# A change to a kernel

A Trainium2 kernel in Tile. Each change is traced through the code before it is run; then its result is given, and at the end why.

## The inputs

The reference program's inputs, by name, type and shape:

~~~text
x: float32 [8, 256, 256]
ctx_1024: float32 [8, 120, 256]
L0_attn_Wq: float32 [256, 1024]
L0_attn_Wk: float32 [256, 1024]
L0_attn_Wv: float32 [256, 1024]
L0_attn_Wo: float32 [1024, 256]
L0_attn_bo: float32 [256]
L0_xattn_Wq: float32 [256, 256]
L0_xattn_Wk: float32 [256, 256]
L0_xattn_Wv: float32 [256, 256]
L0_xattn_gru_wih: float32 [768, 256]
L0_xattn_gru_whh: float32 [768, 256]
L0_xattn_gru_bih: float32 [768]
L0_xattn_gru_bhh: float32 [768]
L0_xattn_slot_norm_w: float32 [256]
L0_xattn_input_norm_w: float32 [256]
L0_ffn_gate_w: float32 [256, 8]
L0_ffn_gate_b: float32 [8]
L0_ffn_sh_w1: float32 [256, 1024]
L0_ffn_sh_b1: float32 [1024]
L0_ffn_sh_w2: float32 [1024, 256]
L0_ffn_sh_b2: float32 [256]
L0_ffn_ew1: float32 [8, 256, 1024]
L0_ffn_eb1: float32 [8, 1024]
L0_ffn_ew2: float32 [8, 1024, 256]
L0_ffn_eb2: float32 [8, 256]
~~~

## The kernel

This version passes the check below.

~~~python
from contextlib import ExitStack
import concourse.bass as bass
import concourse.tile as tile
from concourse import mybir
from concourse.bass import ds, ts
from concourse.masks import make_identity
from concourse._compat import with_exitstack
F32 = mybir.dt.float32
AF = mybir.ActivationFunctionType
ALU = mybir.AluOpType
AX = mybir.AxisListType
B, S, D = 8, 256, 256
NT = B * S
MC = 120
H, HD = 16, 64
NE, FF = 8, 1024
P = 128
DC = D // P
BLK = 512
NBLK = NT // BLK
NSUB = BLK // P
BPB = BLK // S
NPAIR = H // 2
FC = FF // P
ITERS = 3
LN_EPS = 1e-5
RMS_EPS = 1e-6
ATT_EPS = 1e-6
TOPK_EPS = 1e-9
NEG = -1e9
@with_exitstack
def decoder_kernel(
    ctx: ExitStack,
    tc: tile.TileContext,
    x: bass.AP,
    cx: bass.AP,
    wq: bass.AP,
    wk: bass.AP,
    wv: bass.AP,
    wo: bass.AP,
    xwq: bass.AP,
    xwk: bass.AP,
    xwv: bass.AP,
    wihT: bass.AP,
    whhT: bass.AP,
    gate_w: bass.AP,
    sh_w1: bass.AP,
    sh_w2: bass.AP,
    ew1: bass.AP,
    ew2: bass.AP,
    vecs: bass.AP,
    rows: bass.AP,
    b2: bass.AP,
    out: bass.AP,
):
    nc = tc.nc
    const = ctx.enter_context(tc.tile_pool(name="const", bufs=1))
    act = ctx.enter_context(tc.tile_pool(name="act", bufs=1))
    stat = ctx.enter_context(tc.tile_pool(name="stat", bufs=4))
    wff = ctx.enter_context(tc.tile_pool(name="wff", bufs=2))
    ps_big = ctx.enter_context(tc.tile_pool(name="ps_big", bufs=2, space=bass.MemoryType.PSUM))
    ps_bk = ctx.enter_context(tc.tile_pool(name="ps_bk", bufs=4, space=bass.MemoryType.PSUM))
    def big(name):
        return ps_big.tile([P, 2, 512], F32, tag="big", name=name)
    def bank(name):
        return ps_bk.tile([P, 512], F32, tag="bk", name=name)
    flip = [0]
    def evac(dst, src):
        flip[0] ^= 1
        if flip[0]:
            nc.vector.tensor_copy(dst, src)
        else:
            nc.scalar.copy(dst, src)
    X = [act.tile([P, NSUB, D], F32, tag=f"X{i}", name=f"X{i}") for i in range(NBLK)]
    XT = [act.tile([P, DC, BLK], F32, tag=f"XT{i}", name=f"XT{i}") for i in range(NBLK)]
    def load_x(i):
        nc.sync.dma_start(X[i], x[ts(i, BLK), :].rearrange("(n p) d -> p n d", p=P))
    ident = const.tile([P, P], F32, name="ident")
    make_identity(nc, ident)
    ones = const.tile([P, P], F32, name="ones")
    nc.vector.memset(ones, 1.0)
    eps_ln = const.tile([P, 1], F32, name="eps_ln")
    nc.vector.memset(eps_ln, LN_EPS)
    eps_rms = const.tile([P, 1], F32, name="eps_rms")
    nc.vector.memset(eps_rms, RMS_EPS)
    mask = const.tile([P, 384], F32, name="mask")
    nc.vector.memset(mask, 0.0)
    for c0 in (0, 256):
        nc.gpsimd.affine_select(
            out=mask[:, c0 : c0 + P],
            in_=mask[:, c0 : c0 + P],
            compare_op=ALU.is_ge,
            fill=NEG,
            base=0,
            pattern=[[-1, P]],
            channel_multiplier=1,
        )
    rank = const.tile([P, NE], F32, name="rank")
    nc.gpsimd.iota(
        rank, pattern=[[-1, NE]], base=NE, channel_multiplier=0, allow_small_or_imprecise_dtypes=True
    )
    load_x(0)
    vec_sb = const.tile([P, vecs.shape[1]], F32, name="vec_sb")
    row_sb = const.tile([1, rows.shape[1]], F32, name="row_sb")
    b2_sb = const.tile([NE + 1, D], F32, name="b2_sb")
    gate_sb = const.tile([P, DC, NE], F32, name="gate_sb")
    b1c = vec_sb[:, 0 : (NE + 1) * FC].rearrange("p (e c) -> p e c", c=FC)
    v0 = (NE + 1) * FC
    bih = vec_sb[:, v0 : v0 + 6]
    bhh = vec_sb[:, v0 + 6 : v0 + 12]
    w_slot = vec_sb[:, v0 + 12 : v0 + 14]
    w_inp = vec_sb[:, v0 + 14 : v0 + 16]
    bo_row = row_sb[:, 0:D]
    gb_row = row_sb[:, D : D + NE]
    xwq_sb = const.tile([P, DC, D], F32, name="xwq_sb")
    xwk_sb = const.tile([P, DC, D], F32, name="xwk_sb")
    xwv_sb = const.tile([P, DC, D], F32, name="xwv_sb")
    wih_sb = const.tile([P, DC, 3 * D], F32, name="wih_sb")
    whh_sb = const.tile([P, DC, 3 * D], F32, name="whh_sb")
    def load_stage2():
        for t, w in ((xwk_sb, xwk), (xwq_sb, xwq), (xwv_sb, xwv), (wih_sb, wihT), (whh_sb, whhT), (gate_sb, gate_w)):
            nc.sync.dma_start(t, w.rearrange("(c p) o -> p c o", p=P))
        nc.sync.dma_start(b2_sb, b2)
    def load_expert(e):
        w1, w2 = (sh_w1, sh_w2) if e == NE else (ew1[e], ew2[e])
        w1_sb = wff.tile([P, DC, FF], F32, tag="w1", name=f"w1_{e}")
        w2_sb = wff.tile([P, FC, D], F32, tag="w2", name=f"w2_{e}")
        nc.sync.dma_start(w1_sb, w1.rearrange("(c p) f -> p c f", p=P))
        nc.sync.dma_start(w2_sb, w2.rearrange("(c p) d -> p c d", p=P))
        return w1_sb, w2_sb
    def to_feature_major(i):
        for dc in range(DC):
            pt = bank(f"xt_{i}_{dc}")
            for n in range(NSUB):
                nc.tensor.transpose(pt[:, ts(n, P)], X[i][:, n, ts(dc, P)], ident)
            evac(XT[i][:, dc, :], pt)
    def layernorm(i):
        mv = stat.tile([P, NSUB, 2], F32, tag="mv", name="mv")
        for n in range(NSUB):
            st = stat.tile([P, 6], F32, tag="bnst", name="bnst")
            nc.vector.bn_stats(st, X[i][:, n, :])
            nc.vector.bn_aggr(mv[:, n, :], st)
        rstd = stat.tile([P, NSUB], F32, tag="rstd", name="rstd")
        nc.scalar.activation(rstd, mv[:, :, 1], AF.Sqrt, bias=eps_ln)
        nc.vector.reciprocal(rstd, rstd)
        for n in range(NSUB):
            nc.vector.tensor_scalar(
                X[i][:, n, :], X[i][:, n, :], mv[:, n, 0:1], rstd[:, n : n + 1], ALU.subtract, ALU.mult
            )
    with (
        tc.tile_pool(name="a1", bufs=1) as a1,
        tc.tile_pool(name="a2", bufs=2) as a2,
        tc.tile_pool(name="a4", bufs=4) as a4,
    ):
        wq_sb = a1.tile([P, DC, H * HD], F32, name="wq_sb")
        wk_sb = a1.tile([P, DC, H * HD], F32, name="wk_sb")
        wv_sb = a1.tile([P, DC, H * HD], F32, name="wv_sb")
        wo_sb = a1.tile([P, NPAIR, D], F32, name="wo_sb")
        for t, w in ((wv_sb, wv), (wq_sb, wq), (wk_sb, wk), (wo_sb, wo)):
            nc.sync.dma_start(t, w.rearrange("(c p) o -> p c o", p=P))
        nc.sync.dma_start(row_sb, rows)
        for i in range(1, NBLK):
            load_x(i)
        nc.sync.dma_start(vec_sb, vecs)
        load_stage2()
        for i in range(NBLK):
            to_feature_major(i)
            V = []
            for bi in range(BPB):
                v = a2.tile([P, 2, H * HD], F32, tag="v", name=f"v_{i}_{bi}", bufs=3)
                for j in range(2):
                    pv = big(f"pv_{i}_{bi}_{j}")
                    for hf in range(2):
                        for dc in range(DC):
                            nc.tensor.matmul(
                                pv[:, hf, :],
                                XT[i][:, dc, ts(2 * bi + j, P)],
                                wv_sb[:, dc, ts(hf, 512)],
                                start=dc == 0,
                                stop=dc == DC - 1,
                            )
                    evac(v[:, j, :], pv.rearrange("p a b -> p (a b)"))
                V.append(v)
            OT = [a2.tile([P, NPAIR, S], F32, tag="ot", name=f"ot_{i}_{bi}") for bi in range(BPB)]
            for qd in range(H // 4):
                qT = a2.tile([P, 2, BLK], F32, tag="qT", name=f"qT_{i}_{qd}")
                kT = a2.tile([P, 2, BLK], F32, tag="kT", name=f"kT_{i}_{qd}")
                for t, w in ((qT, wq_sb), (kT, wk_sb)):
                    pq = big(f"pq_{i}_{qd}")
                    for pr in range(2):
                        for dc in range(DC):
                            nc.tensor.matmul(
                                pq[:, pr, :],
                                w[:, dc, ts(2 * qd + pr, P)],
                                XT[i][:, dc, :],
                                start=dc == 0,
                                stop=dc == DC - 1,
                            )
                    if t is qT:
                        nc.scalar.mul(t, pq, HD**-0.5)
                    else:
                        nc.vector.tensor_copy(t, pq)
                for bi in range(BPB):
                    t0 = bi * S
                    sc = a2.tile([P, 4, 384], F32, tag="sc", name=f"sc_{i}_{qd}_{bi}", bufs=3)
                    for pr in range(2):
                        pp = big(f"pp_{i}_{qd}_{bi}_{pr}")
                        for hh in range(2):
                            r = slice(hh * HD, (hh + 1) * HD)
                            nc.tensor.matmul(
                                pp[:, hh, 0:P],
                                qT[r, pr, ds(t0, P)],
                                kT[r, pr, ds(t0, P)],
                                start=True,
                                stop=True,
                            )
                            nc.tensor.matmul(
                                pp[:, hh, P:384],
                                qT[r, pr, ds(t0 + P, P)],
                                kT[r, pr, ds(t0, S)],
                                start=True,
                                stop=True,
                            )
                        nc.vector.tensor_tensor(
                            sc[:, ts(pr, 2), :],
                            pp[:, :, 0:384],
                            mask.unsqueeze(1).to_broadcast([P, 2, 384]),
                            ALU.add,
                        )
                    seg = (slice(0, P), slice(P, 384))
                    nmax = stat.tile([P, 2, 4], F32, tag="nmax", name="nmax")
                    sums = stat.tile([P, 2, 4], F32, tag="sums", name="sums")
                    for t in range(2):
                        nc.vector.tensor_reduce(nmax[:, t, :], sc[:, :, seg[t]], AX.X, ALU.max, negate=True)
                    for h in range(4):
                        for t in range(2):
                            nc.scalar.activation(
                                sc[:, h, seg[t]],
                                sc[:, h, seg[t]],
                                AF.Exp,
                                bias=nmax[:, t, h : h + 1],
                                accum_out=sums[:, t, h : h + 1],
                            )
                    nc.vector.reciprocal(sums, sums)
                    for t in range(2):
                        w = seg[t].stop - seg[t].start
                        nc.gpsimd.tensor_tensor(
                            sc[:, :, seg[t]],
                            sc[:, :, seg[t]],
                            sums[:, t, :].unsqueeze(2).to_broadcast([P, 4, w]),
                            ALU.mult,
                        )
                    po = bank(f"po_{i}_{qd}_{bi}").rearrange("p (a b) -> p a b", b=S)
                    for h in range(4):
                        pt = bank(f"pt_{i}_{qd}_{bi}_{h}")
                        for c in range(3):
                            nc.tensor.transpose(pt[:, ts(c, P)], sc[:, h, ts(c, P)], ident)
                        pT = a4.tile([P, 384], F32, tag="pT", name="pT")
                        evac(pT, pt[:, 0:384])
                        r = slice((h % 2) * HD, (h % 2 + 1) * HD)
                        hc = ts(4 * qd + h, HD)
                        nc.tensor.matmul(
                            po[r, h // 2, 0:S], V[bi][:, 0, hc], pT[:, 0:S], start=True, stop=False
                        )
                        nc.tensor.matmul(
                            po[r, h // 2, P:S], V[bi][:, 1, hc], pT[:, S:384], start=False, stop=True
                        )
                    evac(OT[bi][:, ts(qd, 2), :], po)
            for n2 in range(NSUB // 2):
                py = bank(f"py_{i}_{n2}").rearrange("p (a b) -> p a b", b=D)
                for a in range(2):
                    for pr in range(NPAIR):
                        nc.tensor.matmul(
                            py[:, a, :], OT[n2][:, pr, ts(a, P)], wo_sb[:, pr, :], start=pr == 0, stop=False
                        )
                    nc.tensor.matmul(py[:, a, :], ones[0:1, :], bo_row, start=False, stop=True)
                nc.vector.tensor_tensor(X[i][:, ts(n2, 2), :], py, X[i][:, ts(n2, 2), :], ALU.add)
            layernorm(i)
            to_feature_major(i)
    experts = {NE: load_expert(NE), 0: load_expert(0)}
    with tc.tile_pool(name="b1", bufs=1) as b1, tc.tile_pool(name="b2", bufs=2) as b2p:
        M = b1.tile([P, DC, B, MC], F32, name="M")
        G = b1.tile([MC, B, 3 * D], F32, name="G")
        brz = b1.tile([P, 4], F32, name="brz")
        nc.vector.tensor_tensor(brz, bih[:, 0:4], bhh[:, 0:4], ALU.add)
        with tc.tile_pool(name="bp", bufs=1) as bp:
            c_sb = bp.tile([MC, B, D], F32, name="c_sb")
            nc.sync.dma_start(c_sb, cx.rearrange("b m d -> m b d"))
            csq = bp.tile([MC, B, D], F32, name="csq")
            nc.gpsimd.tensor_tensor(csq, c_sb, c_sb, ALU.mult)
            cr = bp.tile([MC, B], F32, name="cr")
            nc.vector.tensor_reduce(cr, csq, AX.X, ALU.add)
            nc.scalar.activation(cr, cr, AF.Sqrt, bias=eps_rms[:MC], scale=1.0 / D)
            nc.vector.reciprocal(cr, cr)
            nc.gpsimd.tensor_tensor(c_sb, c_sb, cr.unsqueeze(2).to_broadcast([MC, B, D]), ALU.mult)
            pnT = bp.tile([P, DC, B, MC], F32, name="pnT")
            for dc in range(DC):
                for hf in range(2):
                    pt = bank(f"pn_{dc}_{hf}")
                    for k in range(4):
                        nc.tensor.transpose(
                            pt[:, ds(k * MC, MC)], c_sb[:, 4 * hf + k, ts(dc, P)], ident[:MC, :MC]
                        )
                    nc.vector.tensor_scalar(
                        pnT[:, dc, ts(hf, 4), :].rearrange("p b m -> p (b m)"),
                        pt[:, 0 : 4 * MC],
                        w_inp[:, dc : dc + 1],
                        None,
                        ALU.mult,
                    )
            AT = bp.tile([P, DC, D], F32, name="AT")
            C = bp.tile([P, DC, 3 * D], F32, name="C")
            for d in range(DC):
                pa = bank(f"pa_{d}")
                for o in range(DC):
                    nc.tensor.matmul(
                        pa[:, 0:D], xwk_sb[:, o, ts(d, P)], xwq_sb[:, o, :], start=o == 0, stop=o == DC - 1
                    )
                evac(AT[:, d, :], pa[:, 0:D])
                pc = big(f"pc_{d}")
                for hf in range(2):
                    for o in range(DC):
                        nc.tensor.matmul(
                            pc[:, hf, 0:384],
                            xwv_sb[:, o, ts(d, P)],
                            wih_sb[:, o, ts(hf, 384)],
                            start=o == 0,
                            stop=o == DC - 1,
                        )
                evac(C[:, d, :].rearrange("p (a b) -> p a b", a=2), pc[:, :, 0:384])
            for d in range(DC):
                for hf in range(2):
                    pm = bank(f"pm_{d}_{hf}")
                    for o in range(DC):
                        nc.tensor.matmul(
                            pm[:, 0 : 4 * MC],
                            AT[:, o, ts(d, P)],
                            pnT[:, o, ts(hf, 4), :].rearrange("p b m -> p (b m)"),
                            start=o == 0,
                            stop=o == DC - 1,
                        )
                    nc.vector.tensor_scalar(
                        M[:, d, ts(hf, 4), :].rearrange("p b m -> p (b m)"),
                        pm[:, 0 : 4 * MC],
                        w_slot[:, d : d + 1],
                        D**-0.5,
                        ALU.mult,
                        ALU.mult,
                    )
            for b in range(B):
                pg = big(f"pg_{b}")
                for hf in range(2):
                    for o in range(DC):
                        nc.tensor.matmul(
                            pg[:MC, hf, 0:384],
                            pnT[:, o, b, :],
                            C[:, o, ts(hf, 384)],
                            start=o == 0,
                            stop=o == DC - 1,
                        )
                evac(G[:, b, :].rearrange("p (a c) -> p a c", a=2), pg[:MC, :, 0:384])
        def attend(it, i):
            sq = b2p.tile([P, DC, BLK], F32, tag="sq", name=f"sq_{it}_{i}")
            nc.gpsimd.tensor_tensor(sq, XT[i], XT[i], ALU.mult)
            pr = bank(f"pr_{it}_{i}")
            for dc in range(DC):
                nc.tensor.matmul(pr[:MC, :], ones[:, :MC], sq[:, dc, :], start=dc == 0, stop=dc == DC - 1)
            rr = b2p.tile([MC, BLK], F32, tag="rr", name=f"rr_{it}_{i}")
            nc.scalar.activation(rr, pr[:MC, :], AF.Sqrt, bias=eps_rms[:MC], scale=1.0 / D)
            nc.vector.reciprocal(rr, rr)
            pz = bank(f"pz_{it}_{i}")
            for bi in range(BPB):
                for dc in range(DC):
                    nc.tensor.matmul(
                        pz[:MC, ts(bi, S)],
                        M[:, dc, BPB * i + bi, :],
                        XT[i][:, dc, ts(bi, S)],
                        start=dc == 0,
                        stop=dc == DC - 1,
                    )
            at = b2p.tile([MC, BPB, S], F32, tag="at", name=f"at_{it}_{i}", bufs=4)
            atf = at.rearrange("p a b -> p (a b)")
            nc.vector.tensor_tensor(atf, pz[:MC, :], rr, ALU.mult)
            nm = stat.tile([MC, BPB], F32, tag="nm", name="nm")
            sm = stat.tile([MC, BPB], F32, tag="sm", name="sm")
            nc.vector.tensor_reduce(nm, at, AX.X, ALU.max, negate=True)
            for bi in range(BPB):
                nc.scalar.activation(
                    at[:, bi, :], at[:, bi, :], AF.Exp, bias=nm[:, bi : bi + 1], accum_out=sm[:, bi : bi + 1]
                )
            nc.vector.reciprocal(sm, sm)
            nc.gpsimd.tensor_tensor(at, at, sm.unsqueeze(2).to_broadcast([MC, BPB, S]), ALU.mult)
            pd = bank(f"pd_{it}_{i}")
            nc.tensor.matmul(pd[:MC, :], ones[:MC, :MC], atf, start=True, stop=True)
            den = b2p.tile([MC, BLK], F32, tag="rr", name=f"den_{it}_{i}")
            nc.vector.tensor_scalar(den, pd[:MC, :], ATT_EPS, None, ALU.add)
            nc.vector.reciprocal(den, den)
            nc.vector.tensor_tensor(atf, atf, den, ALU.mult)
            return at
        def gru(it, i, at):
            sT = XT[i]
            def gate(g, hidden, given):
                pg = big(f"gate_{it}_{i}_{g}")
                for oc in range(DC):
                    o = ts(DC * g + oc, P)
                    if hidden:
                        for dc in range(DC):
                            nc.tensor.matmul(
                                pg[:, oc, :],
                                whh_sb[:, dc, o],
                                sT[:, dc, :],
                                start=dc == 0,
                                stop=not given and dc == DC - 1,
                            )
                    if given:
                        for bi in range(BPB):
                            nc.tensor.matmul(
                                pg[:, oc, ts(bi, S)],
                                G[:, BPB * i + bi, o],
                                at[:, bi, :],
                                start=not hidden,
                                stop=not hidden or bi == BPB - 1,
                            )
                return pg
            def tmp(tag):
                return b2p.tile([P, DC, BLK], F32, tag=tag, name=f"{tag}_{it}_{i}")
            r, z, n = tmp("r"), tmp("z"), tmp("n")
            p_r = gate(0, True, True)
            for oc in range(DC):
                nc.scalar.activation(r[:, oc, :], p_r[:, oc, :], AF.Sigmoid, bias=brz[:, oc : oc + 1])
            p_h = gate(2, True, False)
            for oc in range(DC):
                nc.vector.scalar_tensor_tensor(
                    n[:, oc, :], p_h[:, oc, :], bhh[:, 4 + oc : 5 + oc], r[:, oc, :], ALU.add, ALU.mult
                )
            p_x = gate(2, False, True)
            nc.vector.tensor_tensor(n, p_x, n, ALU.add)
            p_z = gate(1, True, True)
            for oc in range(DC):
                nc.scalar.activation(z[:, oc, :], p_z[:, oc, :], AF.Sigmoid, bias=brz[:, 2 + oc : 3 + oc])
            for oc in range(DC):
                nc.scalar.activation(n[:, oc, :], n[:, oc, :], AF.Tanh, bias=bih[:, 4 + oc : 5 + oc])
            nc.gpsimd.tensor_tensor(r, sT, n, ALU.subtract)
            nc.gpsimd.tensor_tensor(r, r, z, ALU.mult)
            nc.vector.tensor_tensor(sT, r, n, ALU.add)
        for it in range(ITERS):
            ats = [attend(it, i) for i in range(NBLK)]
            for i in range(NBLK):
                gru(it, i, ats[i])
        for i in range(NBLK):
            for n2 in range(NSUB // 2):
                pt = bank(f"st_{i}_{n2}").rearrange("p (a b) -> p a b", b=D)
                for a in range(2):
                    for dc in range(DC):
                        nc.tensor.transpose(
                            pt[:, a, ts(dc, P)], XT[i][:, dc, ts(2 * n2 + a, P)], ident
                        )
                nc.vector.tensor_tensor(X[i][:, ts(n2, 2), :], pt, X[i][:, ts(n2, 2), :], ALU.add)
            layernorm(i)
            to_feature_major(i)
    with tc.tile_pool(name="f1", bufs=1) as f1, tc.tile_pool(name="f2", bufs=2) as f2:
        W = []
        WT = []
        def route(i):
            shape = [P, NSUB, NE]
            def t(name):
                return f2.tile(shape, F32, tag=name, name=f"{name}_{i}")
            def s(name):
                return f2.tile([P, NSUB], F32, tag=name, name=f"{name}_{i}")
            def wide(a):
                return a.unsqueeze(2).to_broadcast(shape)
            def tt(o, a, b, op):
                nc.vector.tensor_tensor(o, a, b, op)
            pl = bank(f"pl_{i}")[:, 0 : NSUB * NE].rearrange("p (n e) -> p n e", e=NE)
            for n in range(NSUB):
                for dc in range(DC):
                    nc.tensor.matmul(
                        pl[:, n, :], XT[i][:, dc, ts(n, P)], gate_sb[:, dc, :], start=dc == 0, stop=False
                    )
                nc.tensor.matmul(pl[:, n, :], ones[0:1, :], gb_row, start=False, stop=True)
            pb, mx, sm = t("pb"), s("mx"), s("sm")
            nc.vector.tensor_reduce(mx, pl, AX.X, ALU.max)
            tt(pb, pl, wide(mx), ALU.subtract)
            nc.scalar.activation(pb, pb, AF.Exp)
            nc.vector.tensor_reduce(sm, pb, AX.X, ALU.add)
            nc.vector.reciprocal(sm, sm)
            tt(pb, pb, wide(sm), ALU.mult)
            rankb = rank.unsqueeze(1).to_broadcast(shape)
            def best(src, k):
                top, first, hot = s(f"top{k}"), s(f"first{k}"), t(f"hot{k}")
                nc.vector.tensor_reduce(top, src, AX.X, ALU.max)
                tt(hot, src, wide(top), ALU.is_equal)
                tt(hot, hot, rankb, ALU.mult)
                nc.vector.tensor_reduce(first, hot, AX.X, ALU.max)
                tt(hot, hot, wide(first), ALU.is_equal)
                return top, hot
            top1, hot1 = best(pb, 1)
            rest = t("rest")
            nc.vector.scalar_tensor_tensor(rest, hot1, -2.0, pb, ALU.mult, ALU.add)
            top2, hot2 = best(rest, 2)
            den = s("den")
            tt(den, top1, top2, ALU.add)
            nc.vector.tensor_scalar(den, den, TOPK_EPS, None, ALU.add)
            nc.vector.reciprocal(den, den)
            tt(hot1, hot1, hot2, ALU.add)
            tt(hot1, hot1, pb, ALU.mult)
            w = f1.tile([P, NSUB, NE + 1], F32, tag=f"w{i}", name=f"w{i}")
            nc.vector.memset(w, 1.0)
            tt(w[:, :, 0:NE], hot1, wide(den), ALU.mult)
            pw = bank(f"pw_{i}")
            for n in range(NSUB):
                nc.tensor.matmul(pw[: NE + 1, ts(n, P)], w[:, n, :], ident, start=True, stop=True)
            wT = f1.tile([NE + 1, BLK], F32, tag=f"wT{i}", name=f"wT{i}")
            nc.vector.tensor_copy(wT, pw[: NE + 1, :])
            W.append(w)
            WT.append(wT)
        def up(e, i):
            w1_sb = experts[e][0]
            hT = f2.tile([P, FC, BLK], F32, tag="hT", name=f"hT_{e}_{i}")
            for c2 in range(FC // 2):
                ph = big(f"ph_{e}_{i}_{c2}")
                for a in range(2):
                    c = 2 * c2 + a
                    for dc in range(DC):
                        nc.tensor.matmul(
                            ph[:, a, :],
                            w1_sb[:, dc, ts(c, P)],
                            XT[i][:, dc, :],
                            start=dc == 0,
                            stop=dc == DC - 1,
                        )
                    nc.scalar.activation(
                        hT[:, c, :], ph[:, a, :], AF.Gelu_apprx_tanh, bias=b1c[:, e, c : c + 1]
                    )
            return hT
        def down(e, i, hT):
            w2_sb = experts[e][1]
            for n2 in range(NSUB // 2):
                po = bank(f"pf_{e}_{i}_{n2}").rearrange("p (a b) -> p a b", b=D)
                for a in range(2):
                    n = 2 * n2 + a
                    for c in range(FC):
                        nc.tensor.matmul(
                            po[:, a, :],
                            hT[:, c, ts(n, P)],
                            w2_sb[:, c, :],
                            start=c == 0,
                            stop=e != NE and c == FC - 1,
                        )
                    if e == NE:
                        nc.tensor.matmul(po[:, a, :], WT[i][:, ts(n, P)], b2_sb, start=False, stop=True)
                if e == NE:
                    xs = X[i][:, ts(n2, 2), :].rearrange("p a b -> p (a b)")
                    nc.vector.scalar_tensor_tensor(
                        xs, xs, 2.0, po.rearrange("p a b -> p (a b)"), ALU.mult, ALU.add
                    )
                else:
                    for a in range(2):
                        n = 2 * n2 + a
                        nc.vector.scalar_tensor_tensor(
                            X[i][:, n, :], po[:, a, :], W[i][:, n, e : e + 1], X[i][:, n, :], ALU.mult, ALU.add
                        )
            if e == NE - 1:
                layernorm(i)
                nc.sync.dma_start(out[ts(i, BLK), :].rearrange("(n p) d -> p n d", p=P), X[i])
        for i in range(NBLK):
            route(i)
        pending = None
        for e in (NE, *range(NE)):
            if e not in experts:
                experts[e] = load_expert(e)
            for i in range(NBLK):
                hT = up(e, i)
                if pending is not None:
                    down(*pending)
                pending = (e, i, hT)
        down(*pending)
def kernel(**inputs):
    import numpy as _np
    import concourse.bacc as _bacc
    import concourse.tile as _tile
    from concourse import mybir as _mybir
    from concourse.bass_utils import run_bass_kernel_spmd as _run
    a = {k: _np.asarray(v) for k, v in inputs.items()}
    def columns(v):
        return v.reshape(-1, P).T
    b1 = _np.concatenate([a["L0_ffn_eb1"].reshape(-1), a["L0_ffn_sh_b1"]])
    vecs = _np.concatenate(
        [
            columns(v)
            for v in (
                b1,
                a["L0_xattn_gru_bih"],
                a["L0_xattn_gru_bhh"],
                a["L0_xattn_slot_norm_w"],
                a["L0_xattn_input_norm_w"],
            )
        ],
        axis=1,
    )
    rows = _np.concatenate([a["L0_attn_bo"], a["L0_ffn_gate_b"]])[None, :]
    b2 = _np.concatenate([a["L0_ffn_eb2"], a["L0_ffn_sh_b2"][None, :]], axis=0)
    args_np = [
        ("x", a["x"].reshape(NT, D)),
        ("ctx", a["ctx_1024"]),
        ("wq", a["L0_attn_Wq"]),
        ("wk", a["L0_attn_Wk"]),
        ("wv", a["L0_attn_Wv"]),
        ("wo", a["L0_attn_Wo"]),
        ("xwq", a["L0_xattn_Wq"]),
        ("xwk", a["L0_xattn_Wk"]),
        ("xwv", a["L0_xattn_Wv"]),
        ("wihT", a["L0_xattn_gru_wih"].T),
        ("whhT", a["L0_xattn_gru_whh"].T),
        ("gate_w", a["L0_ffn_gate_w"]),
        ("sh_w1", a["L0_ffn_sh_w1"]),
        ("sh_w2", a["L0_ffn_sh_w2"]),
        ("ew1", a["L0_ffn_ew1"]),
        ("ew2", a["L0_ffn_ew2"]),
        ("vecs", vecs),
        ("rows", rows),
        ("b2", b2),
    ]
    nc = _bacc.Bacc("TRN2", target_bir_lowering=False, num_devices=1)
    arrays, args = {}, []
    for name, v in args_np:
        v = _np.ascontiguousarray(v)
        arrays[f"in_{name}_dram"] = v
        args.append(
            nc.dram_tensor(f"in_{name}_dram", v.shape, _mybir.dt.from_np(v.dtype), kind="ExternalInput").ap()
        )
    args.append(nc.dram_tensor("out_0_dram", (NT, D), F32, kind="ExternalOutput").ap())
    with _tile.TileContext(nc) as tc:
        decoder_kernel(tc, *args)
    r = _run(nc, [arrays], core_ids=[0])
    return r.results[0]["out_0_dram"].reshape(B, S, D)
~~~

## The check

Each version is built for the chip and then run in the instruction-level simulator with its race detector on. The run must end, and the outputs must be finite and agree with the reference within bounds. A version can fail by a data race, a semaphore race, a deadlock, NaN or inf, wrong values, a read of memory that it has not written, or a refusal by the build. The simulator fills memory that was never written with NaN and refuses most reads of bytes that still belong to an earlier tile. Tile gives a tile its slot at its first write; tiles of one tag take their slots in the order in which the code first writes them, while other ready work may be reordered; a deadlock over slots is found when the kernel is built.

## Change 1, to the kernel above

~~~diff
--- before.py
+++ after.py
@@ -6,6 +6,7 @@
 from concourse.masks import make_identity
 from concourse._compat import with_exitstack
 F32 = mybir.dt.float32
+I32 = mybir.dt.int32
 AF = mybir.ActivationFunctionType
 ALU = mybir.AluOpType
 AX = mybir.AxisListType
@@ -23,6 +24,9 @@
 NPAIR = H // 2
 FC = FF // P
 ITERS = 3
+RT = 256
+NTILE = (2 * NT + NE * (RT - 1)) // RT
+NSTEP = NT // RT
 LN_EPS = 1e-5
 RMS_EPS = 1e-6
 ATT_EPS = 1e-6
@@ -121,12 +125,11 @@
         for t, w in ((xwk_sb, xwk), (xwq_sb, xwq), (xwv_sb, xwv), (wih_sb, wihT), (whh_sb, whhT), (gate_sb, gate_w)):
             nc.sync.dma_start(t, w.rearrange("(c p) o -> p c o", p=P))
         nc.sync.dma_start(b2_sb, b2)
-    def load_expert(e):
-        w1, w2 = (sh_w1, sh_w2) if e == NE else (ew1[e], ew2[e])
-        w1_sb = wff.tile([P, DC, FF], F32, tag="w1", name=f"w1_{e}")
-        w2_sb = wff.tile([P, FC, D], F32, tag="w2", name=f"w2_{e}")
-        nc.sync.dma_start(w1_sb, w1.rearrange("(c p) f -> p c f", p=P))
-        nc.sync.dma_start(w2_sb, w2.rearrange("(c p) d -> p c d", p=P))
+    def load_shared():
+        w1_sb = const.tile([P, DC, FF], F32, name="sh1")
+        w2_sb = const.tile([P, FC, D], F32, name="sh2")
+        nc.sync.dma_start(w1_sb, sh_w1.rearrange("(c p) f -> p c f", p=P))
+        nc.sync.dma_start(w2_sb, sh_w2.rearrange("(c p) d -> p c d", p=P))
         return w1_sb, w2_sb
     def to_feature_major(i):
         for dc in range(DC):
@@ -134,18 +137,18 @@
             for n in range(NSUB):
                 nc.tensor.transpose(pt[:, ts(n, P)], X[i][:, n, ts(dc, P)], ident)
             evac(XT[i][:, dc, :], pt)
-    def layernorm(i):
+    def layernorm(x):
         mv = stat.tile([P, NSUB, 2], F32, tag="mv", name="mv")
         for n in range(NSUB):
             st = stat.tile([P, 6], F32, tag="bnst", name="bnst")
-            nc.vector.bn_stats(st, X[i][:, n, :])
+            nc.vector.bn_stats(st, x[:, n, :])
             nc.vector.bn_aggr(mv[:, n, :], st)
         rstd = stat.tile([P, NSUB], F32, tag="rstd", name="rstd")
         nc.scalar.activation(rstd, mv[:, :, 1], AF.Sqrt, bias=eps_ln)
         nc.vector.reciprocal(rstd, rstd)
         for n in range(NSUB):
             nc.vector.tensor_scalar(
-                X[i][:, n, :], X[i][:, n, :], mv[:, n, 0:1], rstd[:, n : n + 1], ALU.subtract, ALU.mult
+                x[:, n, :], x[:, n, :], mv[:, n, 0:1], rstd[:, n : n + 1], ALU.subtract, ALU.mult
             )
     with (
         tc.tile_pool(name="a1", bufs=1) as a1,
@@ -275,9 +278,9 @@
                         )
                     nc.tensor.matmul(py[:, a, :], ones[0:1, :], bo_row, start=False, stop=True)
                 nc.vector.tensor_tensor(X[i][:, ts(n2, 2), :], py, X[i][:, ts(n2, 2), :], ALU.add)
-            layernorm(i)
+            layernorm(X[i])
             to_feature_major(i)
-    experts = {NE: load_expert(NE), 0: load_expert(0)}
+    shared = load_shared()
     with tc.tile_pool(name="b1", bufs=1) as b1, tc.tile_pool(name="b2", bufs=2) as b2p:
         M = b1.tile([P, DC, B, MC], F32, name="M")
         G = b1.tile([MC, B, 3 * D], F32, name="G")
@@ -456,11 +459,38 @@
                             pt[:, a, ts(dc, P)], XT[i][:, dc, ts(2 * n2 + a, P)], ident
                         )
                 nc.vector.tensor_tensor(X[i][:, ts(n2, 2), :], pt, X[i][:, ts(n2, 2), :], ALU.add)
-            layernorm(i)
+            layernorm(X[i])
             to_feature_major(i)
     with tc.tile_pool(name="f1", bufs=1) as f1, tc.tile_pool(name="f2", bufs=2) as f2:
-        W = []
+        xd = tc.dram_tile([NTILE * RT, D], F32, name="xd")
+        yd = tc.dram_tile([NTILE * RT, D], F32, name="yd")
+        nsub_all = NBLK * NSUB
+        hot1 = f1.tile([P, nsub_all, NE], F32, name="hot1")
+        hot2 = f1.tile([P, nsub_all, NE], F32, name="hot2")
+        wt1 = f1.tile([P, nsub_all], F32, name="wt1")
+        wt2 = f1.tile([P, nsub_all], F32, name="wt2")
         WT = []
+        upper = f1.tile([P, P], F32, name="upper")
+        nc.vector.memset(upper, 1.0)
+        nc.gpsimd.affine_select(
+            out=upper,
+            in_=upper,
+            compare_op=ALU.is_gt,
+            fill=0.0,
+            base=0,
+            pattern=[[1, P]],
+            channel_multiplier=-1,
+        )
+        steps = f1.tile([P, NSTEP], F32, name="steps")
+        nc.gpsimd.iota(
+            steps, pattern=[[RT, NSTEP]], base=0, channel_multiplier=0, allow_small_or_imprecise_dtypes=True
+        )
+        tiles = f1.tile([P, NTILE], F32, name="tiles")
+        nc.gpsimd.iota(
+            tiles, pattern=[[1, NTILE]], base=0, channel_multiplier=0, allow_small_or_imprecise_dtypes=True
+        )
+        def tt(o, a, b, op):
+            nc.vector.tensor_tensor(o, a, b, op)
         def route(i):
             shape = [P, NSUB, NE]
             def t(name):
@@ -469,8 +499,6 @@
                 return f2.tile([P, NSUB], F32, tag=name, name=f"{name}_{i}")
             def wide(a):
                 return a.unsqueeze(2).to_broadcast(shape)
-            def tt(o, a, b, op):
-                nc.vector.tensor_tensor(o, a, b, op)
             pl = bank(f"pl_{i}")[:, 0 : NSUB * NE].rearrange("p (n e) -> p n e", e=NE)
             for n in range(NSUB):
                 for dc in range(DC):
@@ -486,95 +514,212 @@
             nc.vector.reciprocal(sm, sm)
             tt(pb, pb, wide(sm), ALU.mult)
             rankb = rank.unsqueeze(1).to_broadcast(shape)
-            def best(src, k):
-                top, first, hot = s(f"top{k}"), s(f"first{k}"), t(f"hot{k}")
+            def best(src, k, hot):
+                top, first = s(f"top{k}"), s(f"first{k}")
                 nc.vector.tensor_reduce(top, src, AX.X, ALU.max)
                 tt(hot, src, wide(top), ALU.is_equal)
                 tt(hot, hot, rankb, ALU.mult)
                 nc.vector.tensor_reduce(first, hot, AX.X, ALU.max)
                 tt(hot, hot, wide(first), ALU.is_equal)
-                return top, hot
-            top1, hot1 = best(pb, 1)
+                return top
+            blk = ts(i, NSUB)
+            top1 = best(pb, 1, hot1[:, blk, :])
             rest = t("rest")
-            nc.vector.scalar_tensor_tensor(rest, hot1, -2.0, pb, ALU.mult, ALU.add)
-            top2, hot2 = best(rest, 2)
+            nc.vector.scalar_tensor_tensor(rest, hot1[:, blk, :], -2.0, pb, ALU.mult, ALU.add)
+            top2 = best(rest, 2, hot2[:, blk, :])
             den = s("den")
             tt(den, top1, top2, ALU.add)
             nc.vector.tensor_scalar(den, den, TOPK_EPS, None, ALU.add)
             nc.vector.reciprocal(den, den)
-            tt(hot1, hot1, hot2, ALU.add)
-            tt(hot1, hot1, pb, ALU.mult)
-            w = f1.tile([P, NSUB, NE + 1], F32, tag=f"w{i}", name=f"w{i}")
+            tt(wt1[:, blk], top1, den, ALU.mult)
+            tt(wt2[:, blk], top2, den, ALU.mult)
+            w = f2.tile([P, NSUB, NE + 1], F32, tag="w", name=f"w{i}")
+            both = t("both")
             nc.vector.memset(w, 1.0)
-            tt(w[:, :, 0:NE], hot1, wide(den), ALU.mult)
+            tt(both, hot1[:, blk, :], hot2[:, blk, :], ALU.add)
+            tt(both, both, pb, ALU.mult)
+            tt(w[:, :, 0:NE], both, wide(den), ALU.mult)
             pw = bank(f"pw_{i}")
             for n in range(NSUB):
                 nc.tensor.matmul(pw[: NE + 1, ts(n, P)], w[:, n, :], ident, start=True, stop=True)
             wT = f1.tile([NE + 1, BLK], F32, tag=f"wT{i}", name=f"wT{i}")
             nc.vector.tensor_copy(wT, pw[: NE + 1, :])
-            W.append(w)
             WT.append(wT)
-        def up(e, i):
-            w1_sb = experts[e][0]
-            hT = f2.tile([P, FC, BLK], F32, tag="hT", name=f"hT_{e}_{i}")
+        def place():
+            shape = [P, nsub_all, NE]
+            cur = f1.tile(shape, F32, name="cur")
+            tt(cur, hot1, hot2, ALU.add)
+            pc = bank("place").rearrange("p (a n e) -> p a n e", n=nsub_all, e=NE)
+            for a, tri in ((0, upper), (1, ones)):
+                nc.tensor.matmul(
+                    pc[:, a, :, :].rearrange("p n e -> p (n e)"),
+                    tri,
+                    cur.rearrange("p n e -> p (n e)"),
+                    start=True,
+                    stop=True,
+                )
+            run = [f1.tile(shape, F32, name=f"run{k}") for k in range(2)]
+            nc.vector.tensor_copy(run[0], pc[:, 1, :, :])
+            k, step = 0, 1
+            while step < nsub_all:
+                nc.vector.tensor_copy(run[1 - k][:, 0:step, :], run[k][:, 0:step, :])
+                tt(run[1 - k][:, step:, :], run[k][:, step:, :], run[k][:, : nsub_all - step, :], ALU.add)
+                k, step = 1 - k, 2 * step
+            total = run[k][:, nsub_all - 1, :]
+            more = f1.tile([P, NE, NSTEP], F32, name="more")
+            tt(
+                more,
+                total.unsqueeze(2).to_broadcast([P, NE, NSTEP]),
+                steps.unsqueeze(1).to_broadcast([P, NE, NSTEP]),
+                ALU.is_gt,
+            )
+            num = f1.tile([P, NE], F32, name="num")
+            nc.vector.tensor_reduce(num, more, AX.X, ALU.add)
+            end = [f1.tile([P, NE], F32, name=f"end{k}") for k in range(2)]
+            nc.vector.tensor_copy(end[0], num)
+            q, step = 0, 1
+            while step < NE:
+                nc.vector.tensor_copy(end[1 - q][:, 0:step], end[q][:, 0:step])
+                tt(end[1 - q][:, step:], end[q][:, step:], end[q][:, : NE - step], ALU.add)
+                q, step = 1 - q, 2 * step
+            base = f1.tile([P, NE], F32, name="base")
+            tt(base, end[q], num, ALU.subtract)
+            nc.vector.tensor_scalar(base, base, float(RT), None, ALU.mult)
+            past = f1.tile([P, NTILE, NE], F32, name="past")
+            tt(
+                past,
+                end[q].unsqueeze(1).to_broadcast([P, NTILE, NE]),
+                tiles.unsqueeze(2).to_broadcast([P, NTILE, NE]),
+                ALU.is_le,
+            )
+            te = f1.tile([P, NTILE], F32, name="te")
+            nc.vector.tensor_reduce(te, past, AX.X, ALU.add)
+            nc.vector.tensor_scalar(te, te, float(NE - 1), None, ALU.min)
+            tei = f1.tile([P, NTILE], I32, name="tei")
+            nc.vector.tensor_copy(tei, te)
+            tt(run[k], run[k], pc[:, 1, :, :], ALU.subtract)
+            tt(run[k], run[k], pc[:, 0, :, :], ALU.add)
+            tt(run[k], run[k], base.unsqueeze(1).to_broadcast(shape), ALU.add)
+            slots = []
+            for j, hot in enumerate((hot1, hot2)):
+                tt(hot, hot, run[k], ALU.mult)
+                row = f1.tile([P, nsub_all], F32, name=f"row{j}")
+                nc.vector.tensor_reduce(row, hot, AX.X, ALU.add)
+                slot = f1.tile([P, nsub_all], I32, name=f"slot{j}")
+                nc.vector.tensor_copy(slot, row)
+                slots.append(slot)
+            return slots, tei
+        def up(w1_sb, bias, rhs, name, width):
+            hT = f2.tile([P, FC, width], F32, tag=f"hT{width}", name=f"hT_{name}")
             for c2 in range(FC // 2):
-                ph = big(f"ph_{e}_{i}_{c2}")
+                ph = big(f"ph_{name}_{c2}")
                 for a in range(2):
                     c = 2 * c2 + a
                     for dc in range(DC):
                         nc.tensor.matmul(
-                            ph[:, a, :],
+                            ph[:, a, 0:width],
                             w1_sb[:, dc, ts(c, P)],
-                            XT[i][:, dc, :],
+                            rhs[:, dc, :],
                             start=dc == 0,
                             stop=dc == DC - 1,
                         )
                     nc.scalar.activation(
-                        hT[:, c, :], ph[:, a, :], AF.Gelu_apprx_tanh, bias=b1c[:, e, c : c + 1]
+                        hT[:, c, :], ph[:, a, 0:width], AF.Gelu_apprx_tanh, bias=bias[:, c : c + 1]
                     )
             return hT
-        def down(e, i, hT):
-            w2_sb = experts[e][1]
+        Z = [f1.tile([P, NSUB, D], F32, name=f"Z{i}") for i in range(NBLK)]
+        def shared_up(i):
+            return up(shared[0], b1c[:, NE, :], XT[i], f"s{i}", BLK)
+        def shared_down(i, hT):
+            w2_sb = shared[1]
             for n2 in range(NSUB // 2):
-                po = bank(f"pf_{e}_{i}_{n2}").rearrange("p (a b) -> p a b", b=D)
+                po = bank(f"pf_s{i}_{n2}").rearrange("p (a b) -> p a b", b=D)
                 for a in range(2):
                     n = 2 * n2 + a
                     for c in range(FC):
-                        nc.tensor.matmul(
-                            po[:, a, :],
-                            hT[:, c, ts(n, P)],
-                            w2_sb[:, c, :],
-                            start=c == 0,
-                            stop=e != NE and c == FC - 1,
-                        )
-                    if e == NE:
-                        nc.tensor.matmul(po[:, a, :], WT[i][:, ts(n, P)], b2_sb, start=False, stop=True)
-                if e == NE:
-                    xs = X[i][:, ts(n2, 2), :].rearrange("p a b -> p (a b)")
-                    nc.vector.scalar_tensor_tensor(
-                        xs, xs, 2.0, po.rearrange("p a b -> p (a b)"), ALU.mult, ALU.add
-                    )
-                else:
-                    for a in range(2):
-                        n = 2 * n2 + a
-                        nc.vector.scalar_tensor_tensor(
-                            X[i][:, n, :], po[:, a, :], W[i][:, n, e : e + 1], X[i][:, n, :], ALU.mult, ALU.add
-                        )
-            if e == NE - 1:
-                layernorm(i)
-                nc.sync.dma_start(out[ts(i, BLK), :].rearrange("(n p) d -> p n d", p=P), X[i])
+                        nc.tensor.matmul(po[:, a, :], hT[:, c, ts(n, P)], w2_sb[:, c, :], start=c == 0, stop=False)
+                    nc.tensor.matmul(po[:, a, :], WT[i][:, ts(n, P)], b2_sb, start=False, stop=True)
+                nc.vector.scalar_tensor_tensor(
+                    Z[i][:, ts(n2, 2), :].rearrange("p a b -> p (a b)"),
+                    X[i][:, ts(n2, 2), :].rearrange("p a b -> p (a b)"),
+                    2.0,
+                    po.rearrange("p a b -> p (a b)"),
+                    ALU.mult,
+                    ALU.add,
+                )
+        def tile_in(t):
+            xg = f2.tile([P, 2, D], F32, tag="xg", name=f"xg_{t}")
+            nc.sync.dma_start(xg, xd[ts(t, RT), :].rearrange("(n p) d -> p n d", p=P))
+            e = nc.sync.value_load(tei[0:1, t : t + 1], min_val=0, max_val=NE - 1)
+            w1_sb = wff.tile([P, DC, FF], F32, tag="w1", name=f"w1_{t}")
+            w2_sb = wff.tile([P, FC, D], F32, tag="w2", name=f"w2_{t}")
+            bt = f2.tile([P, FC], F32, tag="bt", name=f"bt_{t}")
+            nc.sync.dma_start(bt, vecs[:, ds(e * FC, FC)])
+            nc.sync.dma_start(w1_sb, ew1[ds(e, 1), :, :].rearrange("e (c p) f -> p (e c) f", p=P))
+            nc.sync.dma_start(w2_sb, ew2[ds(e, 1), :, :].rearrange("e (c p) d -> p (e c) d", p=P))
+            pt = bank(f"xg_{t}").rearrange("p (c r) -> p c r", c=DC)
+            for dc in range(DC):
+                for n in range(2):
+                    nc.tensor.transpose(pt[:, dc, ts(n, P)], xg[:, n, ts(dc, P)], ident)
+            xgT = f2.tile([P, DC, RT], F32, tag="xgT", name=f"xgT_{t}")
+            nc.vector.tensor_copy(xgT, pt)
+            return w1_sb, w2_sb, bt, xgT
+        def tile_down(t, w2_sb, hT):
+            po = bank(f"pf_{t}").rearrange("p (a b) -> p a b", b=D)
+            for a in range(2):
+                for c in range(FC):
+                    nc.tensor.matmul(
+                        po[:, a, :], hT[:, c, ts(a, P)], w2_sb[:, c, :], start=c == 0, stop=c == FC - 1
+                    )
+            yo = f2.tile([P, 2, D], F32, tag="yo", name=f"yo_{t}")
+            nc.vector.tensor_copy(yo, po)
+            nc.sync.dma_start(yd[ts(t, RT), :].rearrange("(n p) d -> p n d", p=P), yo)
         for i in range(NBLK):
             route(i)
+        slots, tei = place()
+        for i in range(NBLK):
+            for n in range(NSUB):
+                for slot in slots:
+                    g = i * NSUB + n
+                    nc.gpsimd.indirect_dma_start(
+                        out=xd[:, :],
+                        out_offset=bass.IndirectOffsetOnAxis(ap=slot[:, g : g + 1], axis=0),
+                        in_=X[i][:, n, :],
+                        in_offset=None,
+                    )
         pending = None
-        for e in (NE, *range(NE)):
-            if e not in experts:
-                experts[e] = load_expert(e)
-            for i in range(NBLK):
-                hT = up(e, i)
-                if pending is not None:
-                    down(*pending)
-                pending = (e, i, hT)
-        down(*pending)
+        for i in range(NBLK // 2):
+            hT = shared_up(i)
+            if pending is not None:
+                shared_down(*pending)
+            pending = (i, hT)
+        shared_down(*pending)
+        pending = None
+        for t in range(NTILE):
+            w1_sb, w2_sb, bt, xgT = tile_in(t)
+            hT = up(w1_sb, bt, xgT, f"t{t}", RT)
+            if pending is not None:
+                tile_down(*pending)
+            pending = (t, w2_sb, hT)
+        tile_down(*pending)
+        for i in range(NBLK // 2, NBLK):
+            shared_down(i, shared_up(i))
+        for i in range(NBLK):
+            for n in range(NSUB):
+                g = i * NSUB + n
+                for slot, wt in zip(slots, (wt1, wt2)):
+                    y = f2.tile([P, D], F32, tag="y", name=f"y_{g}", bufs=6)
+                    nc.gpsimd.indirect_dma_start(
+                        out=y,
+                        out_offset=None,
+                        in_=yd[:, :],
+                        in_offset=bass.IndirectOffsetOnAxis(ap=slot[:, g : g + 1], axis=0),
+                    )
+                    nc.vector.scalar_tensor_tensor(
+                        Z[i][:, n, :], y, wt[:, g : g + 1], Z[i][:, n, :], ALU.mult, ALU.add
+                    )
+            layernorm(Z[i])
+            nc.sync.dma_start(out[ts(i, BLK), :].rearrange("(n p) d -> p n d", p=P), Z[i])
 def kernel(**inputs):
     import numpy as _np
     import concourse.bacc as _bacc
~~~

### Trace

1. The diff by hunk.
 - New constants: `I32`, `RT = 256`, `NTILE = (2 * NT + NE * (RT - 1)) // RT`, `NSTEP`.
 - `load_shared` puts `sh1` and `sh2` into `const`. The `wff` tags `w1`, `w2` now serve the tiles of routed tokens.
 - `layernorm` takes a tensor instead of an index.
 - In the FFN phase, DRAM tiles `xd`, `yd` of `[NTILE * RT, D]`, and `hot1`, `hot2`, `wt1`, `wt2`, `upper`, `steps`, `tiles`.
 - `best` writes into slices of `hot1`/`hot2`; `w` moves to `f2`.
 - `place` uses one PSUM bank and computes slot numbers and the expert of each tile.
 - `up` gets a width and tags `hT512`, `hT256`; `Z`, `shared_up`, `shared_down`, `tile_in`, `tile_down` are new.
 - The main loop becomes scatter, shared half, 23 tiles, shared half, gather, `layernorm(Z[i])`, store.

2. Constants. NT = 2048, so 2*NT = 4096 and NE*(RT-1) = 2040. 6136 // 256 = 23. `xd` and `yd` therefore have 5888 rows. The number of tiles is at most 23 for any split of 4096 assignments into 8 groups, each rounded up to 256. Slot numbers stay below 5888, so no index goes out of bounds.

3. `place`, first stage. The select keeps 1 where j - p > 0, so `upper[k, m]` is 1 for k < m, and the matmul with it counts earlier tokens in the sub-block. The matmul with `ones` gives the sub-block totals. The bank is viewed as 4 x 16 x 8; outputs use columns 0..127 and 128..255. Both have `start=True`; by the Trainium skill's PSUM page that clears bits over the bank but leaves data, and neither group needs a second accumulation, so the first result survives.

4. `place`, scans. Steps 1, 2, 4, 8 over 16 sub-blocks leave the inclusive sum in `run[k]`. Subtracting `pc[:, 1]` makes it exclusive, adding `pc[:, 0]` adds the prefix inside the sub-block, and `base` adds 256 times the earlier experts' tile counts. Each vector instruction has one PSUM input. `num` counts the multiples 0, 256, ..., 1792 below `total`; an expert gets at most 2048 tokens, so eight steps suffice. `te` counts experts whose end is at or below t and is clamped to 7. The integers are exact in fp32.

5. Weights. `wt1 = top1 * den`, and `rest` leaves the second choice's probability unchanged, so `wt2 = top2 * den` is right. `wT` still carries the routed weights and a 1, so `b2_sb` gives all output biases in `shared_down`. `tile_down` adds none. The values agree with the earlier formula.

6. Slots of rotating tags. For t = 0, 1, `w2` takes slots 0 and 1. At t = 2 slot 0 is needed, and its last reader `tile_down(0)` stands in trip t = 1, earlier in the code. `hT256` behaves the same: `up(2)` follows `tile_down(0)`. At t = 22, `tile_down(21)` is called after `up(22)`, then the final call closes. The shared halves each call `shared_down` before a third `hT512`. No circular wait shows.

7. Is there space? Bytes per partition: `const` about 39912 with the 16384 added, `act` 32768, `wff` 32768, `stat` about 608: 106056. Attention pools: 32768 + 24576 + 16384 + 16384 + 18432 + 6144 = 114688. The sum 220744 exceeds the usable space of about 208 KiB if `wff` counts during attention. No `wff` tile is written before the FFN phase now, because its loads need `tei`; without it the sum is 187976 and fits. The FFN phase itself is about 29.4 KB in `f1`, 68.9 KB in `f2`, plus 106056: about 204400, which fits. Whether an unused pool reserves its bytes is not printed, so a refusal is possible but not certain.

8. Who writes `xd`? Only this loop:
 `out=xd[:, :], out_offset=bass.IndirectOffsetOnAxis(ap=slot[:, g : g + 1], axis=0)`.
 It runs 4 x 4 x 2 = 32 times with 128 rows each: 4096 rows. Each (token, choice) pair has its own slot, so no row is repeated. No memset or plain DMA touches `xd` before or after.

9. Who reads it? `nc.sync.dma_start(xg, xd[ts(t, RT), :]...)` for t = 0..22 reads all 5888 rows. The difference is 1792 rows that nothing wrote, whatever the routing. For example, if expert 0 has 500 tokens, it holds tiles 0 and 1; rows 500..511 have no writer, and t = 1 reads them. With exact multiples of 256 everywhere, tiles 16..22 would be wholly unwritten and still read. Tile orders the read after the scatters, but that supplies no bytes.

10. Could the padding be harmless? In `up` a token is a column of `rhs`, and in `tile_down` a row of `po`, so padding stays in its own rows there. The gathers use only valid slots of `yd`. The token transpose mixes rows only if it is evaluated arithmetically with the identity. Thus the padding may never reach `out`. That does not remove the read: the simulator gives NaN for these rows. The check forbids both the unwritten read and NaN on the way. The suspicion holds on every schedule.

11. Remaining order. `yd` rows are all written by 23 stores before the gathers; every access goes through tiles, so waits are generated. `Z` is written by `shared_down` for each i before the gather adds to it. `value_load` and the DMAs that use `e` are on one engine. `vecs`, `ew1`, `ew2` dynamic slices stay in range for e in 0..7. GpSimd gets no PSUM operand.

12. Weighing. The read of 1792 never-written `xd` rows is certain for every input and schedule. The space refusal in step 7 would come earlier but depends on how an unused pool is charged. NaN is the consequence of the read and could be what is reported first. The forecast is a failure through the read of unwritten DRAM rows in `tile_in`.

Verdict before the run: it reads memory that it has not written, or goes out of bounds (chance of passing: 12 in 100).

### Result

The version was refused by the build.

~~~text
ValueError: Not enough space for pool "a2" with 74 kb per partition, max_allocated=0 in MemoryType.SB. There was 71.9375 kb per partition left
  Pool allocated at kernel.py:155
  line 779, in kernel: decoder_kernel(tc, *args)
~~~

## Trying a fix

Step 7 found this: the empty `wff` pool is charged during attention. Pool `a2` needs 74 kb and finds 71.9375; `a4` would need 6 more. Opening `wff` beside `f1`, where `tile_in` first uses it, frees its 32 kb and keeps `sh1` and `sh2` resident.

~~~diff
--- before.py
+++ after.py
@@ -62,5 +62,4 @@
     act = ctx.enter_context(tc.tile_pool(name="act", bufs=1))
     stat = ctx.enter_context(tc.tile_pool(name="stat", bufs=4))
-    wff = ctx.enter_context(tc.tile_pool(name="wff", bufs=2))
     ps_big = ctx.enter_context(tc.tile_pool(name="ps_big", bufs=2, space=bass.MemoryType.PSUM))
     ps_bk = ctx.enter_context(tc.tile_pool(name="ps_bk", bufs=4, space=bass.MemoryType.PSUM))
@@ -462,5 +461,9 @@
             layernorm(X[i])
             to_feature_major(i)
-    with tc.tile_pool(name="f1", bufs=1) as f1, tc.tile_pool(name="f2", bufs=2) as f2:
+    with (
+        tc.tile_pool(name="wff", bufs=2) as wff,
+        tc.tile_pool(name="f1", bufs=1) as f1,
+        tc.tile_pool(name="f2", bufs=2) as f2,
+    ):
         xd = tc.dram_tile([NTILE * RT, D], F32, name="xd")
         yd = tc.dram_tile([NTILE * RT, D], F32, name="yd")
~~~

Attention now has about 103.9 kb for the 80 kb of `a2` and `a4`. The `b1`, `b2`, `bp` phase, which would also overflow with `wff` open, totals about 179 kb, and the FFN phase about 200 of 208 kb. Space should close. The fault of steps 8 to 10 remains: `tile_in` reads `xd` rows without a writer. If the simulator refuses that or the NaN, this run fails; that weighs most. Chance of passing: 30 in 100.

The patched version produced NaN or inf.

~~~text
NonfiniteError: xd_3976 has 58368 nan elements, 89.0625%
~~~

### A second try, on top of the first

The run shows that the first fault is gone: the space now suffices, and the fault it hid appears. The message counts 58368 NaN elements in `xd_3976`, 89.0625%, which makes 65536 elements. That equals one `tile_in` read, `RT * D`, or 256 rows of 256; 228 rows are NaN and 28 hold tokens, so it is likely the last, partly filled tile of an expert. The scatters write `2 * NT` = 4096 distinct rows, while the 23 loads `xd[ts(t, RT), :]` read 5888. Change 1 added this padded layout without a writer for 1792 rows. A repair can give every row finite bytes before the scatters. Filling `xd` cures it at the source; clearing `xg` would not, since its load overwrites it, and `yd` is stored whole.

~~~diff
--- before.py
+++ after.py
@@ -468,4 +468,8 @@
         xd = tc.dram_tile([NTILE * RT, D], F32, name="xd")
         yd = tc.dram_tile([NTILE * RT, D], F32, name="yd")
+        zero = f1.tile([P, 2, D], F32, name="zero")
+        nc.vector.memset(zero, 0.0)
+        for t in range(NTILE):
+            nc.sync.dma_start(xd[ts(t, RT), :].rearrange("(n p) d -> p n d", p=P), zero)
         nsub_all = NBLK * NSUB
         hot1 = f1.tile([P, nsub_all, NE], F32, name="hot1")
~~~

The 23 stores cover all 5888 rows and stand before the scatters, so Tile should make each scatter wait for them. Padding rows then yield finite Gelu values that no gather selects. `zero` adds 2 kb, for about 202 of 208 kb. The stores have the form of the `yd` stores. What remains is the order between fills and indirect writes, and anything past the first `xd` load, which no run has reached. Chance of passing: 80 in 100.

The patched version passed the check.

The last run confirms the fill of `xd`; the run before it had already built with `wff` moved. Neither was run on a chip. The patch cures both faults and keeps the change; it costs the early opening of `wff`, 2 kb for `zero` and 23 more stores to `xd`. The first try's "Step 7 found this" says too much: step 7 formed the sum but left open whether the unused pool is charged. The second try's "before the scatters" holds for a fill that covers the token rows too; a fill of the padding rows alone would only have to come before the loads of `xd`. The forecast's "anything past the first `xd` load, which no run has reached" is unproven: the NaN message does not say which load was refused.

## Why change 1 failed

The message leaves `a2` 71.9375 kb. Of 208 kb, about 72 remain only if the 32 kb of `wff` are charged, though none of its tiles is yet written; without them about 104 would remain, and `a2` would fit. That shows the rule: a pool takes its full size when it is opened. Before the change `const` was 16384 bytes smaller, so `wff` could stay open through attention. The build refused, so there was no program. Second rule: allocating a DRAM tile writes nothing, and waits supply no bytes; a load of whole padded tiles needs a writer for the padding too.

The trace in hindsight. Step 7 went wrong. It formed the deciding sum, 220744 against about 208 KiB, then set it aside because "No `wff` tile is written before the FFN phase now". That carries the rule for a tile's slot within its pool over to the pool's own space. The line `wff = ctx.enter_context(tc.tile_pool(name="wff", bufs=2))` opens the pool for the whole kernel, ahead of `a1` and `a2`. Even without `a4` the sum is 214600, already too much. Step 12 then ranked a refusal as merely possible, below a fault that needs a program to run.

The second fault, that of steps 8 to 10, was real but hidden: it showed once the first patch let the version build.

To carry over. When a change adds resident tiles to a long-lived pool, add up every pool open at the tightest phase at full size (for each tag, its bufs times its largest tile), including one whose first tile is written only later.
